# A change to a kernel

A Trainium2 kernel in raw Bass. Each change is traced through the code before it is run; then its result is given, and at the end why.

## The inputs

From the reference program:

~~~python
kernel_name = 'mk_conv_preact_d4_conv_nhwc192_0a1067'
~~~

The reference program's inputs, by name, type and shape:

~~~text
x: float32 [4, 32, 32, 192]
L0_conv_W_in: float32 [192, 768]
L0_conv_conv_w: float32 [384, 1, 3, 3]
L0_conv_conv_b: float32 [384]
L0_conv_W_x: float32 [384, 44]
L0_conv_W_dt: float32 [12, 384]
L0_conv_b_dt: float32 [384]
L0_conv_A_log: float32 [384, 16]
L0_conv_D_param: float32 [384]
L0_conv_W_out: float32 [384, 192]
L0_conv_gamma: float32 [384]
L0_conv_beta: float32 [384]
L1_conv_dw_kernel: float32 [7, 7, 1, 192]
L1_conv_dw_bias: float32 [192]
L1_conv_ln_gamma: float32 [192]
L1_conv_ln_beta: float32 [192]
L1_conv_w0: float32 [192, 768]
L1_conv_b0: float32 [768]
L1_conv_w1: float32 [768, 192]
L1_conv_b1: float32 [192]
L1_conv_gamma: float32 [192]
L2_conv_kernel: float32 [7, 12, 16, 16]
L3_conv_in_proj_w: float32 [899, 192]
L3_conv_conv_w: float32 [512, 1, 3, 3]
L3_conv_conv_b: float32 [512]
L3_conv_dt_bias: float32 [3]
L3_conv_A_log: float32 [12]
L3_conv_Ds: float32 [12]
L3_conv_norm_w: float32 [384]
L3_conv_out_proj_w: float32 [192, 384]
~~~

## The kernel

This version passes the check below. Parts that the changes do not touch are left out, as marked.

~~~python
from contextlib import ExitStack
import concourse.bass as bass
from concourse import mybir
F32 = mybir.dt.float32
BF16 = mybir.dt.bfloat16
U32 = mybir.dt.uint32
ALU = mybir.AluOpType
ACT = mybir.ActivationFunctionType
AX_X = mybir.AxisListType.X
NB, SIDE, C = 4, 32, 192
T = SIDE * SIDE
HALF = 512
CP = 96
CB = C // CP
# ... lines 15 to 17 left out
MLP, MB = 768, 6
K1 = 7
P3, P7 = SIDE + 2, SIDE + K1 - 1
HD, ND = 3, 4
SB = T // 128
# ... lines 23 to 28 left out
TRI = [sum(T - 128 * i for i in range(s)) for s in range(SB + 1)]
# ... lines 30 to 33 left out
TAPS_DVE, TAPS_PE, TAPS_POOL = range(22), range(22, 37), range(37, 49)
TAPS3_DVE, TAPS3_PE = range(4), range(4, 9)
TAPS0_DVE, TAPS0_POOL = range(4), range(4, 9)
FIRST = len(TAPS0_POOL) - 1
PRODUCTS = FIRST + 2 * (len(TAPS_POOL) - 1) + 8 + 6
class Steps:
    def __init__(self, eng, sem, per_image, image):
        self.eng, self.sem, self.per, self.image, self.n = eng, sem, per_image, image, 0
    def done(self, ins):
        ins.then_inc(self.sem, 1)
        self.n += 1
# ... lines 45 to 53 stand in the diff
        def sem(name):
            return ctx.enter_context(nc.semaphore(name))
        WIN = sb("WIN", [CP, CB, 2 * DI])
        CONV0 = sb("CONV0", [128, DB, 9])
        SMALL0 = sb("SMALL0", [128, 5, DB])
        D4 = sb("D4", [128, DB])
        A0 = sb("A0", [128, DB * NS])
        IDENT = sb("IDENT", [128, 128])
        GROUP = sb("GROUP", [CP, CP])
        TRIM = sb("TRIM", [128, 128])
        ONES = sb("ONES", [128, 128])
        SKIP = sb("SKIP", [128, DB, 128])
        GCOL = sb("GCOL", [128, 1])
        MHALF = sb("MHALF", [128, 1])
        MROOT = sb("MROOT", [128, 1])
        EPS5 = sb("EPS5", [128, 1])
        EPS6 = sb("EPS6", [128, 1])
        SMALL3 = sb("SMALL3", [128, 5 + HD + 12 + 12 + DB])
# ... lines 72 to 79 stand in the diff
        XN = STREAM[0:CP, 2 * T:4 * T].rearrange("p (c t) -> p c t", c=CB)
        DTT = STREAM[:, 0:3 * T].rearrange("p (d t) -> p d t", d=DB)
        ST = sb("ST", [CP, CB, 2, 6])
        MV = sb("MV", [CP, CB, 2])
# ... lines 84 to 89 stand in the diff
        XF = area(3072, CB * T, CP).rearrange("p (c t) -> p c t", c=CB)
        XN0 = area(17408, CB * T, CP).rearrange("p (c t) -> p c t", c=CB)
        DTU = area(0, 3 * T).rearrange("p (d t) -> p d t", d=DB)
        U = area(3072, 3 * T).rearrange("p (d t) -> p d t", d=DB)
        DT = area(6144, 3 * T).rearrange("p (d t) -> p d t", d=DB)
        S = area(9216, 12 * T).rearrange("p (d k t) -> p d k t", d=DB, k=4)
# ... lines 96 to 109 left out
        DTR = area(33792, T, RANK + 1)
        BCF = ARENA[32:32 + 2 * NS, 38912:38912 + T]
        Y0 = DTU
# ... lines 113 to 134 stand in the diff
        CCAT = area(5120, 2 * T).rearrange("p (c t) -> p c t", c=2)
        GT = area(7168, TRI[SB])
        DIFF = area(11776, TRI[SB])
# ... lines 138 to 143 left out
        CUMS = area(35352, HD * SB)
# ... lines 145 to 156 left out
        PS = ctx.enter_context(nc.psum_tensor("PS", [128, 8, HALF], F32))
        def banks(first, n=2, p=128):
            return PS[0:p, first:first + n, :].rearrange("p a n -> p (a n)")
        def inner(pad, k, size=P3):
            o = k // 2
            return pad[:, o:o + SIDE, o:o + SIDE]
# ... lines 163 to 169 stand in the diff
            v = (grid, turned)[k % 2](ap)
            return v[:, ::-1, ::-1] if k >= 2 else v
        weights_in = sem("weights_in")
# ... lines 173 to 184 left out
        gn_stats = sem("gn_stats")
        gn_kept = sem("gn_kept")
        gn_sums = sem("gn_sums")
        gn_var = sem("gn_var")
        gn_std = sem("gn_std")
        std_ready = [sem(f"std_ready{i}") for i in range(3)]
        xn_ready = [sem(f"xn_ready{i}") for i in range(4)]
        pads_clear = sem("pads_clear")
# ... lines 193 to 223 left out
        mean_sum = [sem(f"mean_sum{i}") for i in range(2)]
        centered = [sem(f"centered{i}") for i in range(2)]
        squares = [sem(f"squares{i}") for i in range(3)]
        square_sum = [sem(f"square_sum{i}") for i in range(3)]
        z_ready = [sem(f"z_ready{i}") for i in range(2)]
        z_act = [sem(f"z_act{i}") for i in range(2)]
        z_stored = sem("z_stored")
        z_in = sem("z_in")
# ... lines 232 to 237 stand in the diff
        dt3_ready = sem("dt3_ready")
        xbc_ready = sem("xbc_ready")
        softplus_logs3 = sem("softplus_logs3")
# ... lines 241 to 244 left out
        prod_ready = sem("prod_ready")
        prod_used = sem("prod_used")
        pool_conv_done = [sem(f"pool_conv_done{i}") for i in range(4)]
        products_merged = sem("products_merged")
        diags_ready = [sem(f"diags_ready{i}") for i in range(3)]
# ... lines 250 to 272 left out
        y3_ready = sem("y3_ready")
        yacc_added = sem("yacc_added")
        x_final = sem("x_final")
# ... lines 276 to 282 stand in the diff
            eng.sem_inc(settled, 1)
        def stage_end(eng, b, n):
            settle(eng)
            eng.drain().then_inc(stage_done, 1)
            eng.wait_ge(stage_done, b * (5 * STAGES) + 5 * n)
# ... lines 288 to 290 left out
        def _(sp):
            for to, of in WEIGHTS:
                sp.dma_start(whole(to), whole(of)).then_inc(weights_in, 16)
            sp.dma_start(XF[:, :, :], x[0:1].rearrange("o p c t -> (o p) c t")).then_inc(x_in, 16)
            sp.sem_inc(out_written, 16 * CB)
            with sp.Fori(0, NB) as b:
# ... lines 297 to 300 left out
                sp.dma_start(bc_rows[:, :], BCF).then_inc(bc_stored, 16)
# ... lines 302 to 310 left out
                for u in range(UNITS):
                    if u == 2 * NS + 4:
# ... lines 313 to 316 left out
                        for i in range(DB):
                            sp.dma_start(Z0[:, i, :], z_rows[i]).then_inc(z_in, 16)
                        sp.dma_start(WOUT, whole(wout)).then_inc(wout_in, 16)
                        sp.dma_start(X[:, :, :], x[bass.ds(b, 1)].rearrange("o p c t -> (o p) c t")).then_inc(x_in, 16)
                    if u + 2 < UNITS:
# ... lines 322 to 324 left out
                        sp.dma_start(BS[u % 2], bc_rows[n:n + 1, :].to_broadcast([128, T])).then_inc(b_row[u % 2], 16)
                    if u >= 2:
                        sp.wait_ge(cm_ready, b * UNITS + (u - 1))
                        settle(sp)
                    n = NS + u % NS
                    sp.dma_start(CS[:, u % 2, :], bc_rows[n:n + 1, :].to_broadcast([128, T])).then_inc(c_row[u % 2], 16)
# ... lines 331 to 336 stand in the diff
                        settle(sp)
                        sp.dma_start(dt_rows.rearrange("j (s q) -> (j s) q", s=SB), DTC).then_inc(dtc_stored, 16)
                        sp.wait_ge(dtc_stored, b * 16 + 16)
                        settle(sp)
                        for j in range(HD):
                            sp.dma_start(DTROW[:, j, :], dt_rows[j:j + 1, :].to_broadcast([128, T])).then_inc(dt_row[j], 16)
# ... lines 343 to 346 left out
                for c in range(CB):
                    sp.wait_ge(x_final, b * (2 * CB) + 2 * (c + 1))
                    settle(sp)
                    sp.dma_start(out[bass.ds(b, 1)][:, :, c, :].rearrange("o p t -> (o p) t"), X[:, c, :]).then_inc(out_written, 16)
# ... lines 351 to 353 left out
        def _(pool):
            nc.gpsimd.memset(ONES[:, :], 1.0).then_inc(consts_ready, 1)
# ... lines 356 to 359 left out
            nc.gpsimd.memset(EPS6[:, :], 1e-6).then_inc(consts_ready, 1)
            def diagonals(to, w, blocks, taps, p):
                for d in range(blocks):
                    for i, t in enumerate(taps):
                        ins = nc.gpsimd.tensor_scalar(to[:, d, i, :], IDENT[0:p, 0:p], w(d, t), None, ALU.mult)
                return ins
            pool.wait_ge(weights_in, 16 * len(WEIGHTS))
            pool.wait_ge(consts_ready, 10)
            for d in range(DB):
                nc.gpsimd.tensor_scalar(SKIP[:, d, :], IDENT[:, :], D4[:, d:d + 1], None, ALU.mult).then_inc(consts_ready, 1)
            def clear_first_pads():
                nc.gpsimd.memset(PADX[:, :, :, :], 0.0).then_inc(pads_clear, 1)
                diagonals(DIAG0, lambda d, t: CONV0[:, 1, t:t + 1], 1, range(9), 128).then_inc(diags_ready[0], 1)
            clear_first_pads()
            with pool.Fori(0, NB) as b:
                nc.gpsimd.memset(DTR, 1.0).then_inc(ones_row, 1)
                def add_products(to, slots, first, base, n, done):
                    pool.wait_ge(prod_first, b * 5 + first)
                    for i in range(base, base + n):
# ... lines 379 to 385 stand in the diff
                def drive_input(d):
                    if d == 0:
                        pool.wait_ge(dt_ready, b * DB + DB)
                    nc.gpsimd.tensor_tensor(DTU[:, d, :], DT[:, d, :], U[:, d, :], ALU.mult).then_inc(dtu_ready, 1)
                def numerator(u):
# ... lines 391 to 396 left out
                    nc.gpsimd.tensor_tensor(NUM[:, u % 2, :], DTU[:, u // NS, :], BS[u % 2], ALU.mult).then_inc(num_ready, 1)
# ... lines 398 to 401 left out
                for u in range(UNITS):
                    num = NUM[:, u % 2, :]
                    for k in range(4):
# ... lines 405 to 411 left out
                        by = num if k < 2 else NUMT[:, u % 2, :]
                        nc.gpsimd.tensor_tensor(slot, slot, by, ALU.mult).then_inc(drive_ready, 1)
# ... lines 414 to 426 stand in the diff
                diagonals(DIAG3, lambda d, t: CONV3[:, 4, t:t + 1], 1, TAPS3_PE, 128).then_inc(diags_ready[2], 1)
                nc.gpsimd.memset(PAD3[:, :, :, :], 0.0).then_inc(pads_clear, 1)
                stage_end(pool, b, 4)
                add_products(XC[:, 2, :], PROD3, 4, PRODUCTS - 14, 8, pool_conv_done[2])
                add_products(B3, PROD3, 5, PRODUCTS - 6, 6, pool_conv_done[3])
                stage_end(pool, b, 5)
                for j in range(HD):
                    for k in range(1, ND):
# ... lines 435 to 437 left out
                        nc.gpsimd.tensor_copy(grid(XJ[k - 1]), sequence(XC[:, j, :], k)).then_inc(xj_ready, 1)
# ... lines 439 to 442 left out
                stage_end(pool, b, STAGES)
        @block.scalar
        def _(act):
            act.wait_ge(weights_in, 16 * len(WEIGHTS))
# ... lines 447 to 455 stand in the diff
                def softplus(values, biases, scratch, exps_done, done):
                    t1, t2, t3, t4 = scratch[:4]
                    n = values[0].shape[-1]
                    def each(to, func):
                        for i, value in enumerate(values):
                            bias = {} if biases is None else {"bias": biases[:, i:i + 1]}
# ... lines 462 to 465 left out
                    nc.scalar.activation(t4, t1, ACT.Identity, bias=MHALF[:, 0:1], scale=1.0 / 3.0).then_inc(exps_done, 1)
                    each(t3, ACT.Relu)
                    nc.scalar.activation(t2, t1, ACT.Ln, bias=1.0).then_inc(done, 1)
                def layer_std(i, to, first, n, eps):
                    p = to.shape[0]
                    for h in range(2):
                        act.wait_ge(square_sum[i], b * 2 + (h + 1))
                        ins = nc.scalar.activation(to[:, h * HALF:(h + 1) * HALF], PS[0:p, first + h, :], ACT.Ln,
                                                   bias=eps, scale=1.0 / n)
                    st.done(ins)
# ... lines 476 to 494 stand in the diff
                for i in range(DB):
                    act.wait_ge(xval_ready, b * DB + (i + 1))
                    if i == 0:
                        act.wait_ge(pads_clear, b * 4 + 1)
                    nc.scalar.activation(inner(PADX[:, i], 3), grid(banks(2 * i)), ACT.Copy).then_inc(pad_filled, 1)
                act.wait_ge(pad_filled, b * DB + DB)
                products(U[:, 2, :], PROD0, PADX[:, 2], CONV0[:, 2, :], TAPS0_POOL, 3, 0)
                for i in (0, 2, 1):
                    act.wait_ge((conv_done, pe_conv_done[0], conv_done)[i], (b * 2 + 1, b + 1, b * 2 + 2)[i])
                    src = banks(2) if i == 1 else U[:, i, :]
                    nc.scalar.activation(U[:, i, :], src, ACT.Silu, bias=SMALL0[:, 0, i:i + 1]).then_inc(u_ready, 1)
# ... lines 506 to 508 left out
                nc.scalar.activation(DTR[0:RANK, :], banks(6, 2, RANK), ACT.Copy).then_inc(dtr_copied, 1)
                for d in range(DB):
                    act.wait_ge(dtp_ready, b * DB + (d + 1))
                    nc.scalar.activation(SPE[:, d, :], banks(2 + 2 * d), ACT.Abs).then_inc(sp_abs, 1)
# ... lines 513 to 515 left out
                    nc.scalar.activation(SPT[:, d, :], SPE[:, d, :], ACT.Square, bias=MROOT[:, 0:1],
                                         scale=1.0 / ROOT3).then_inc(sp_square, 1)
# ... lines 518 to 539 left out
                def decays(u, c):
# ... lines 541 to 544 left out
                    nc.scalar.activation(banks(2 * c), (DT, DTT)[c][:, u // NS, :], ACT.Exp,
                                         scale=A0[:, u:u + 1]).then_inc(decay_ready, 1)
# ... lines 547 to 553 left out
                def weights(u):
                    for k in (0, 2):
# ... lines 556 to 561 left out
                        nc.scalar.activation(to.rearrange("p k t -> p (k t)"), s.rearrange("p k t -> p (k t)"), ACT.Sigmoid,
                                             bias=GCOL[:, 0:1], scale=A0[:, u:u + 1]).then_inc(weight_ready, 1)
# ... lines 564 to 590 left out
                for h in range(2):
                    for i in range(DB):
                        cols = slice(h * HALF, (h + 1) * HALF)
                        act.wait_ge(centered[0], b * (2 * DB) + (DB * h + i + 1))
                        nc.scalar.activation(SQ0[:, i, cols], Y0[:, i, cols], ACT.Square).then_inc(squares[0], 1)
                for h in range(2):
                    r = R0[:, h * HALF:(h + 1) * HALF]
                    act.wait_ge(square_sum[0], b * 2 + (h + 1))
# ... lines 599 to 610 stand in the diff
                stage_end(act, b, 3)
                group_std(b * 4 + 3)
                stage_end(act, b, 4)
                group_std(b * 4 + 4)
                def fill(i):
                    act.wait_ge(xbc_ready, b * 5 + (i + 1))
                    nc.scalar.activation(inner(PAD3[:, ORDER3[i]], 3), grid(banks(BANK3[i])), ACT.Copy).then_inc(pad3_filled, 1)
# ... lines 618 to 622 left out
                def unmix(d):
                    act.wait_ge(z_ready[1], b * DB + (d + 1))
                    nc.scalar.activation(Z3[:, d, :], banks(4), ACT.Silu).then_inc(z_act[1], 1)
                def input_silu(i):
                    act.wait_ge((conv3_done, conv3_done, pool_conv_done[2])[i], (b * 2 + 1, b * 2 + 2, b + 1)[i])
                    nc.scalar.activation(XC[:, i, :], XC[:, i, :], ACT.Silu, bias=SMALL3[:, i:i + 1]).then_inc(xbc_act, 1)
                def state_silu(i):
# ... lines 630 to 634 left out
                    for k in range(ND):
                        p = slice(64 * (k % 2), 64 * (k % 2) + 64)
                        nc.scalar.activation(cat[p, k // 2, :].rearrange("p (a c) -> p a c", a=SIDE),
                                             sequence(src[p, :], k), ACT.Silu,
                                             bias=SMALL3[p, 3 + i:4 + i]).then_inc(xbc_act, 1)
# ... lines 640 to 666 left out
                for n in range(HEADS):
                    j, k = n // ND, n % ND
                    if k == 0:
                        if n:
                            act.wait_ge(e_ready, b * HEADS + n)
                        for s in range(SB):
                            ins = nc.scalar.activation(DIFF[:, TRI[s]:TRI[s + 1]], CUM[:, j, 128 * s:T], ACT.Relu,
                                                       bias=CUMS[:, j * SB + s:j * SB + s + 1])
# ... lines 675 to 689 left out
        def _(dve):
# ... lines 691 to 701 left out
            def group_sums(st):
                for c in range(CB):
                    ins = v.bn_aggr(MV[:, c, :], ST[:, c].rearrange("p h s -> p (h s)"))
                st.done(ins)
                st.done(v.tensor_tensor(GS[:, :, 1], MV[:, :, 0], MV[:, :, 0], ALU.mult))
                v.tensor_copy(GS[:, :, 0], MV[:, :, 0])
                v.tensor_tensor(GS[:, :, 1], GS[:, :, 1], MV[:, :, 1], ALU.add).then_inc(gn_stats, 1)
# ... lines 709 to 721 left out
            first = Steps(dve, first_steps, 5, 0)
# ... lines 723 to 731 left out
            with dve.Fori(0, NB) as b:
                st = Steps(dve, dve_steps, DVE_STEPS, b)
                def group_norm(layer, to):
                    group_sums(st)
                    group_variance(st, b * 4 + (layer + 1))
                    if layer in (1, 2):
                        dve.wait_ge(pads_clear, b * 4 + (layer + 1))
                    group_apply(st, b * 4 + (layer + 1), X, to, xn_ready[layer])
                def conv(to, acc, pad, w, taps):
                    for t in range(taps):
                        view = pad[:, t // 3:t // 3 + SIDE, t % 3:t % 3 + SIDE]
# ... lines 743 to 819 left out
                def center(i, to, first, n, h):
                    dve.wait_ge(mean_sum[i], b * 2 + (h + 1))
                    for k in range(to.shape[1]):
                        yk = to[:, k, h * HALF:(h + 1) * HALF]
                        ins = v.scalar_tensor_tensor(yk, PS[0:to.shape[0], first + h, :], -1.0 / n, yk, ALU.mult, ALU.add)
                    ins.then_inc(centered[i], 1)
                def normalize(i, to, gamma, r, h):
                    dve.wait_ge(centered[i], b * 2 + (h + 1))
                    dve.wait_ge(std_ready[i], b * 2 + (h + 1))
                    for k in range(to.shape[1]):
                        yk = to[:, k, h * HALF:(h + 1) * HALF]
                        ins = v.scalar_tensor_tensor(yk, yk, gamma[:, k:k + 1], r[:, h * HALF:(h + 1) * HALF], ALU.mult, ALU.mult)
                    st.done(ins)
                for h in range(2):
                    dve.wait_ge(mean_sum[0], b * 2 + (h + 1))
                    for i in range(DB):
                        yi = Y0[:, i, h * HALF:(h + 1) * HALF]
                        v.scalar_tensor_tensor(yi, PS[:, h, :], -1.0 / DI, yi, ALU.mult, ALU.add).then_inc(centered[0], 1)
                dve.wait_ge(z_in, b * (16 * DB) + 16 * DB)
                for h in range(2):
                    half_cols = slice(h * HALF, (h + 1) * HALF)
                    dve.wait_ge(centered[0], b * (2 * DB) + DB * (h + 1))
                    dve.wait_ge(std_ready[0], b * 2 + (h + 1))
# ... lines 843 to 846 left out
                    for i in range(DB):
                        yi = Y0[:, i, half_cols]
                        ins = v.scalar_tensor_tensor(yi, yi, SMALL0[:, 4, i:i + 1], Z0[:, i, half_cols], ALU.add, ALU.mult)
                    ins.then_inc(gated[0], 1)
                dve.wait_ge(x_in, b * 32 + 32)
                for h in range(2):
# ... lines 853 to 898 stand in the diff
                st.done(ins)
                settle(dve)
                stage_end(dve, b, 3)
                group_norm(2, [inner(PAD2[:, c], 3) for c in range(CB)])
# ... lines 903 to 912 left out
                def input_conv(i):
                    dve.wait_ge(pad3_filled, b * 5 + (ORDER3.index(i) + 1))
                    conv(XC[:, i, :], banks(6), PAD3[:, i], CONV3[:, i, :], 9).then_inc(conv3_done, 1)
# ... lines 916 to 921 left out
                def keep_columns(j):
                    dve.wait_ge(cum_turned, b * HD + (j + 1))
                    for h in range(2):
                        at = j * SB + 4 * h
# ... lines 926 to 946 left out
                for t in (7, 8):
                    view = PAD3[:, 3, t // 3:t // 3 + SIDE, t % 3:t % 3 + SIDE]
# ... lines 949 to 966 left out
                def mask(first, last):
                    at = slice(TRI[first], TRI[last + 1])
# ... lines 969 to 972 left out
                for s in range(SB):
                    dve.wait_ge(g_ready, b * SB + (s + 1))
                    g, at = banks(2 * (s % 3)), TRI[s]
# ... lines 976 to 1024 left out
                for c in range(CB):
                    for h in range(2):
                        oc, xc = half(O3, h)[:, c, :], half(X, h)[:, c, :]
# ... lines 1028 to 1034 left out
        def _(pe):
            pe.wait_ge(weights_in, 16 * len(WEIGHTS))
            pe.wait_ge(consts_ready, 10 + DB)
            pe.drain().then_inc(prod_used, 2)
            def group_sums(count):
                pe.wait_ge(gn_stats, count)
                nc.tensor.matmul(PS[0:CP, 0, 0:2 * CB], GROUP[:, :], GS[:, :, :].rearrange("p c s -> p (c s)"),
                                 start=True, stop=True).then_inc(gn_sums, 1)
            group_sums(1)
            with pe.Fori(0, NB) as b:
                def mm(to, w, x, start=True, stop=True):
                    return nc.tensor.matmul(to, w, x, start=start, stop=stop)
                def project(first, p, w, x, kb):
                    for h in range(2):
                        for i in range(kb):
                            ins = mm(PS[0:p, first + h, :], w(i), x(i, h), i == 0, i == kb - 1)
                    return ins
                def cols(ap, h):
# ... lines 1053 to 1060 stand in the diff
                    return ins
                pe.wait_ge(xn_ready[0], b + 1)
                for d in range(DB):
                    project(2 * d, 128, lambda i: WIN[:, i, 128 * d:128 * d + 128],
                            lambda i, h: cols(XN0[:, i, :], h), CB).then_inc(xval_ready, 1)
                pe.wait_ge(diags_ready[0], b + 1)
                pe.wait_ge(pad_filled, b * DB + 2)
                diagonal_conv(2, 128, DIAG0[:, 0], PADX[:, 1], range(9), 3).then_inc(pe_conv_done[0], 1)
# ... lines 1069 to 1075 left out
                for d in range(DB):
                    if d == DB - 1:
                        pe.wait_ge(bc_kept, b + 1)
                    project(2 + 2 * d, 128, lambda i: WDT[:, 128 * d:128 * d + 128], lambda i, h: cols(DTR, h), 1).then_inc(dtp_ready, 1)
# ... lines 1080 to 1116 left out
                for h in range(2):
                    mm(PS[:, h, :], ONES[:, :], cols(Y0[:, DB - 1, :], h), False, True).then_inc(mean_sum[0], 1)
                for h in range(2):
                    for i in range(DB):
                        pe.wait_ge(squares[0], b * (2 * DB) + (DB * h + i + 1))
                        ins = mm(PS[:, 2 + h, :], ONES[:, :], cols(SQ0[:, i, :], h), i == 0, i == DB - 1)
                    ins.then_inc(square_sum[0], 1)
                pe.wait_ge(wout_in, b * 16 + 16)
                for h in range(2):
                    pe.wait_ge(gated[0], b * 2 + (h + 1))
                    for c in range(CB):
                        for i in range(DB):
                            ins = mm(PS[0:CP, 4 + 2 * c + h, :], WOUT[:, i, CP * c:CP * c + CP], cols(Y0[:, i, :], h),
# ... lines 1130 to 1167 stand in the diff
                        for m in range(MB):
                            if c == 0 and h == 0:
                                pe.wait_ge(gelu_done, b * MB + (m + 1))
                            ins = mm(PS[0:CP, 2 * c + h, :], W1[:, m, CP * c:CP * c + CP], cols(G1[:, m, :], h),
# ... lines 1172 to 1175 left out
                pe.wait_ge(xn_ready[2], b + 1)
# ... lines 1177 to 1258 left out
                def outputs(n):
# ... lines 1260 to 1266 left out
                    for h in range(2):
                        for s in range(4 * h + 4):
                            lo = max(HALF * h, 128 * s)
                            at = TRI[s] + lo - 128 * s
# ... lines 1271 to 1303 left out
def kernel(**inputs):
# ... lines 1305 to 1309 left out
    def cols(v, p):
        return np.ascontiguousarray(v.reshape(-1, p).T)
    def rows(w, p):
        return w.reshape(-1, p, w.shape[1]).transpose(1, 0, 2)
# ... lines 1314 to 1319 left out
    h["conv0"] = rows(a["L0_conv_conv_w"].reshape(DI, 9), 128)
    h["small0"] = np.stack([cols(a["L0_conv_" + n], 128) for n in ("conv_b", "b_dt", "D_param", "gamma", "beta")], 1)
    h["alog0"] = rows(a["L0_conv_A_log"], 128).reshape(128, DB * NS)
    wx = np.zeros((DI, 64), np.float32)
    wx[:, :RANK], wx[:, 32:] = a["L0_conv_W_x"][:, :RANK], a["L0_conv_W_x"][:, RANK:]
# ... lines 1325 to 1333 stand in the diff
    grp = 12
    near = np.array([[2, 1], [1, 2], [0, 2], [0, 1], [1, 0], [2, 0]])
    k6, s6 = np.arange(grp) % 6, np.arange(grp) // 6
    sign = np.where(s6 == 0, 1, -1)
    act = (k6[:, None] + sign[:, None] * np.arange(6)[None, :]) % 6
    mult = (k6[:, None] + sign[:, None] * k6[None, :]) % 6 + 6 * (s6[:, None] ^ s6[None, :])
    py, px = np.ones((grp, 7), int), np.ones((grp, 7), int)
# ... lines 1341 to 1351 left out
    def doubled(v):
        return np.concatenate([v[:DI], v[DI:DI + 64], v[DI:DI + 64], v[DI + 64:], v[DI + 64:]], 0)
    h["conv3"] = rows(doubled(a["L3_conv_conv_w"].reshape(DI + 128, 9)), 128)
    h["small3"] = np.concatenate([cols(doubled(a["L3_conv_conv_b"]), 128), on_all(a["L3_conv_dt_bias"]), on_all(a["L3_conv_A_log"]),
                                  on_all(a["L3_conv_Ds"]), cols(a["L3_conv_norm_w"], 128)], 1)
# ... lines 1357 to 1367 stand in the diff
    args.append(nc.dram_tensor("out_x", (NB, CP, CB, T), F32, kind="ExternalOutput").ap())
    args.append(nc.dram_tensor("bc_rows", (2 * NS, T), F32, kind="Internal").ap())
    args.append(nc.dram_tensor("z_rows", (DB, 128, T), F32, kind="Internal").ap())
    args.append(nc.dram_tensor("dt_rows", (HD, T), F32, kind="Internal").ap())
# ... lines 1372 to 1375 left out
~~~

## The check

Each version is built for the chip and then run in the instruction-level simulator with its race detector on. The run must end, and the outputs must be finite and agree with the reference within bounds. A version can fail by a data race, a semaphore race, a deadlock, NaN or inf, wrong values, a read of memory that it has not written, or a refusal by the build. The simulator fills memory that was never written with NaN and refuses most reads of bytes that still belong to an earlier tile. The race detector takes semaphore waits and drains, with what follows from them, as order. Queue order serves between TensorE's matmuls and transposes, except in the row-tile case below; on another engine it does not order a compute instruction's write after an earlier compute instruction's read, whatever the distance. It also counts as data races, when nothing orders them, two engines on one PSUM bank and 32-partition quadrant, reads included; two matmuls from different row tiles of one tiling mode into one bank and quadrant; and two Pool instructions in which different Q7 cores both read or both write the same 16 partitions, the cores being counted from each operand's start partition. A wait on an engine's compute instruction covers its earlier compute instructions. Most reads of SBUF or PSUM bytes last written under another tensor's name are refused, padding included.

## Change 1, to the kernel above

~~~diff
--- before.py
+++ after.py
@@ -45,9 +45,9 @@
         self.eng.wait_ge(self.sem, self.image * self.per + self.n)
     def end(self):
         assert self.n == self.per, (self.sem, self.n)
-ACT_STEPS, DVE_STEPS, STAGES = 6, 84, 6
+ACT_STEPS, DVE_STEPS, STAGES = 6, 83, 6
 def build(nc, x, win, conv0, small0, alog0, wx, wdt, wout, dw1, small1, w0, b0, w1, ke,
-          win3, conv3, small3, wz3, wout3, wdt3, ident, group, tri, out, bc_rows, z_rows, dt_rows):
+          win3, conv3, small3, wz3, wout3, wdt3, ident, group, group1, sides, tri, out, bc_rows, z_rows, dt_rows):
     with ExitStack() as ctx:
         def sb(name, shape, dt=F32):
             return ctx.enter_context(nc.sbuf_tensor(name, shape, dt))
@@ -72,8 +72,8 @@
         CONV3 = sb("CONV3", [128, 5, 9])
         A3 = sb("A3", [128, 12])
         DSUM = sb("DSUM", [128, HD])
-        SMALL1 = sb("SMALL1", [CP, 5, CB])
-        DW1 = sb("DW1", [CP, CB, K1 * K1])
+        SMALL1 = sb("SMALL1", [128, 5, CB])
+        DW1 = sb("DW1", [128, CB, K1 * K1])
         B0 = sb("B0", [128, MB])
         STREAM = sb("STREAM", [128, 4 * T])
         X = STREAM[0:CP, 0:2 * T].rearrange("p (c t) -> p c t", c=CB)
@@ -84,6 +84,8 @@
         GS = sb("GS", [CP, CB, 2])
         GM = sb("GM", [CP, CB, 2])
         GV = sb("GV", [CP, CB, 2])
+        GM1 = sb("GM1", [128, CB, 2])
+        GV1 = sb("GV1", [128, CB, 2])
         ARENA = sb("ARENA", [128, 45568])
         def area(at, n, p=128):
             return ARENA[0:p, at:at + n]
@@ -113,22 +115,29 @@
         SQ0 = area(9216, 3 * T).rearrange("p (d t) -> p d t", d=DB)
         Z0 = area(12288, 3 * T).rearrange("p (d t) -> p d t", d=DB)
         R0 = area(23360, T)
-        W0 = area(33400, CB * MLP, CP).rearrange("p (c n) -> p c n", c=CB)
+        W0 = area(27288, 3 * MLP).rearrange("p (c n) -> p c n", c=3)
+        GROUP1 = area(29700, CB * CB * 128, CP).rearrange("p (c d q) -> p c d q", c=CB, d=CB)
+        SIDES = area(30300, CB * 128).rearrange("p (h q) -> p h q", h=CB)
         W1 = area(34936, MB * C).rearrange("p (m n) -> p m n", m=MB)
         KE = area(36088, CB * 7 * C, CP).rearrange("p (c k n) -> p c k n", c=CB, k=7)
         WIN3 = area(38776, CB * 640, CP).rearrange("p (c n) -> p c n", c=CB)
         WZ3 = area(40824, CB * DI, CP).rearrange("p (c n) -> p c n", c=CB)
         WDT3 = area(42504, CB * HD, CP).rearrange("p (c n) -> p c n", c=CB)
         WOUT3 = area(41592, DB * C).rearrange("p (d n) -> p d n", d=DB)
-        PAD1 = area(24400, CB * P7 * P7, CP).rearrange("p (c h w) -> p c h w", c=CB, h=P7)
-        Y1 = area(2888, CB * T, CP).rearrange("p (c t) -> p c t", c=CB)
-        SQ1 = area(4936, CB * T, CP).rearrange("p (c t) -> p c t", c=CB)
-        R1 = area(6984, T, CP)
+        ROWS1 = (SIDE, SIDE // 2)
+        KEPT = SIDE // 2 + 3
+        XS1 = (area(30600, T), area(31624, KEPT * SIDE))
+        PADS1 = area(24400, (P7 + SIDE // 2 + 6) * P7)
+        PAD1 = (PADS1[:, 0:P7 * P7].rearrange("p (h w) -> p h w", w=P7),
+                PADS1[:, P7 * P7:].rearrange("p (h w) -> p h w", w=P7))
+        Y1 = (area(2888, T), area(3912, HALF))
+        SQ1 = (area(4936, T), area(5960, HALF))
+        R1 = area(6984, T)
         G1 = area(8008, MB * T).rearrange("p (m t) -> p m t", m=MB)
         O1 = area(4936, CB * T, CP).rearrange("p (c t) -> p c t", c=CB)
-        PROD1 = area(19264, 2 * T, CP).rearrange("p (s t) -> p s t", s=2)
-        YP1 = area(21312, CB * T, CP).rearrange("p (c t) -> p c t", c=CB)
-        DIAG1 = area(16192, CB * len(TAPS_PE) * CP, CP).rearrange("p (c k q) -> p c k q", c=CB, q=CP)
+        DIAG1 = area(15936, CB * len(TAPS_PE) * 128).rearrange("p (c k q) -> p c k q", c=CB, q=128)
+        PROD1 = area(19776, 2 * T).rearrange("p (s t) -> p s t", s=2)
+        YP1 = (area(21824, T), area(22848, HALF))
         PAD2 = area(0, CB * P3 * P3, CP).rearrange("p (c h w) -> p c h w", c=CB, h=P3)
         XC = area(0, 3 * T).rearrange("p (d t) -> p d t", d=DB)
         BCAT = area(3072, 2 * T).rearrange("p (c t) -> p c t", c=2)
@@ -163,7 +172,7 @@
         def half(ap, h):
             return ap[:, :, h * HALF:(h + 1) * HALF]
         def grid(ap):
-            return ap.rearrange("p (h w) -> p h w", h=SIDE)
+            return ap.rearrange("p (h w) -> p h w", w=SIDE)
         def turned(ap):
             return ap.rearrange("p (h w) -> p w h", h=SIDE)
         def sequence(ap, k):
@@ -232,6 +241,8 @@
         gated = [sem(f"gated{i}") for i in range(2)]
         scaled = sem("scaled")
         layer_out = [sem(f"layer_out{i}") for i in range(4)]
+        x1_ready = sem("x1_ready")
+        split_in = sem("split_in")
         ln1_ready = sem("ln1_ready")
         hidden_ready = sem("hidden_ready")
         gelu_done = sem("gelu_done")
@@ -276,7 +287,7 @@
         WEIGHTS = [(WIN, win), (CONV0, conv0), (SMALL0, small0), (A0, alog0),
                    (IDENT, ident), (GROUP, group), (TRIM, tri), (SMALL3, small3), (CONV3, conv3),
                    (SMALL1, small1), (DW1, dw1), (B0, b0)]
-        LATE = [(W0, w0), (W1, w1), (KE, ke), (WIN3, win3), (WZ3, wz3), (WOUT3, wout3), (WDT3, wdt3)]
+        LATE = [(W0, w0), (W1, w1), (KE, ke), (WIN3, win3), (WZ3, wz3), (WOUT3, wout3), (WDT3, wdt3), (GROUP1, group1), (SIDES, sides)]
         def whole(ap):
             return ap[tuple(slice(None) for _ in ap.shape)]
         def settle(eng):
@@ -331,6 +342,17 @@
                 stage_end(sp, b, 1)
                 for to, of in LATE:
                     sp.dma_start(to, whole(of)).then_inc(late_weights_in, 16)
+                for h in range(2):
+                    sp.wait_ge(x1_ready, b * (2 * CB) + CB * (h + 1))
+                    settle(sp)
+                    lower, upper = ((0, HALF), (HALF - 3 * SIDE, HALF)) if h == 0 else ((HALF, HALF + 3 * SIDE), (HALF, T))
+                    shift = HALF - 3 * SIDE
+                    sp.dma_start(XS1[0][0:CP, h * HALF:(h + 1) * HALF], X[:, 0, h * HALF:(h + 1) * HALF]).then_inc(split_in, 16)
+                    sp.dma_start(XS1[0][CP:128, h * HALF:(h + 1) * HALF],
+                                 X[0:128 - CP, 1, h * HALF:(h + 1) * HALF]).then_inc(split_in, 16)
+                    sp.dma_start(XS1[1][0:64, lower[0]:lower[1]], X[128 - CP:CP, 1, lower[0]:lower[1]]).then_inc(split_in, 16)
+                    sp.dma_start(XS1[1][64:128, upper[0] - shift:upper[1] - shift],
+                                 X[128 - CP:CP, 1, upper[0]:upper[1]]).then_inc(split_in, 16)
                 for n in range(2, STAGES):
                     if n == 5:
                         sp.wait_ge(dtc_ready, b + 1)
@@ -379,7 +401,7 @@
                         pool.wait_ge(prod_ready, b * PRODUCTS + (i + 1))
                         if i > base:
                             pool.wait_ge(prod_used, b * PRODUCTS + (i + 2))
-                        nc.gpsimd.tensor_tensor(to, to, slots[:, i % 2, :], ALU.add).then_inc(prod_used, 1)
+                        nc.gpsimd.tensor_tensor(to, to, slots[:, i % 2, 0:to.shape[-1]], ALU.add).then_inc(prod_used, 1)
                     pool.wait_ge(prod_used, b * PRODUCTS + (base + n + 2))
                     pool.sem_inc(done, 1)
                 add_products(U[:, 2, :], PROD0, 1, 0, FIRST, pool_conv_done[0])
@@ -414,13 +436,13 @@
                         if k == 1 and u + 1 < UNITS and u + 1 not in ON_VECTOR:
                             numerator(u + 1)
                 stage_end(pool, b, 1)
-                nc.gpsimd.memset(PAD1[:, :, :, :], 0.0).then_inc(pads_clear, 1)
-                diagonals(DIAG1, lambda d, t: DW1[:, d, t:t + 1], CB, TAPS_PE, CP).then_inc(diags_ready[1], 1)
+                nc.gpsimd.memset(PADS1, 0.0).then_inc(pads_clear, 1)
+                diagonals(DIAG1, lambda d, t: DW1[:, d, t:t + 1], CB, TAPS_PE, 128).then_inc(diags_ready[1], 1)
                 stage_end(pool, b, 2)
                 nc.gpsimd.memset(PAD2[:, :, :, :], 0.0).then_inc(pads_clear, 1)
                 for c in range(CB):
                     m = len(TAPS_POOL) - 1
-                    add_products(YP1[:, c, :], PROD1, 2 + c, FIRST + m * c, m, pool_conv_done[1])
+                    add_products(YP1[c], PROD1, 2 + c, FIRST + m * c, m, pool_conv_done[1])
                 stage_end(pool, b, 3)
                 pool.wait_ge(xn_ready[2], b + 1)
                 settle(pool)
@@ -447,9 +469,9 @@
             act.wait_ge(consts_ready, 6)
             nc.scalar.activation(A0[:, :], A0[:, :], ACT.Exp).then_inc(a_exp_done, 1)
             nc.scalar.activation(A3[:, :], SMALL3[:, 8:20], ACT.Exp).then_inc(a_exp_done, 1)
-            def group_std(count):
+            def group_std(count, of=GV):
                 act.wait_ge(gn_var, count)
-                nc.scalar.activation(GV[:, :, 0], GV[:, :, 0], ACT.Sqrt, bias=EPS5[0:CP, 0:1]).then_inc(gn_std, 1)
+                nc.scalar.activation(of[:, :, 0], of[:, :, 0], ACT.Sqrt, bias=EPS5[0:of.shape[0], 0:1]).then_inc(gn_std, 1)
             group_std(1)
             with act.Fori(0, NB) as b:
                 st = Steps(act, act_steps, ACT_STEPS, b)
@@ -476,19 +498,15 @@
                     for h in range(2):
                         th = to[:, h * HALF:(h + 1) * HALF]
                         nc.scalar.activation(th, th, ACT.Exp, scale=-0.5).then_inc(std_ready[i], 1)
-                def square(i, to, of):
-                    for h in range(2):
-                        act.wait_ge(centered[i], b * 2 + (h + 1))
-                        nc.scalar.activation(half(to, h), half(of, h), ACT.Square).then_inc(squares[i], 1)
                 def product(to, slots, pad, w, taps, k, base, i):
                     t = taps[i]
-                    view = pad[:, t // k:t // k + SIDE, t % k:t % k + SIDE]
+                    view = pad[:, t // k:t // k + to.shape[-1] // SIDE, t % k:t % k + SIDE]
                     if i == 0:
                         nc.scalar.activation(grid(to), view, ACT.Copy, scale=w[:, t:t + 1]).then_inc(prod_first, 1)
                         return
                     n = base + i - 1
                     act.wait_ge(prod_used, b * PRODUCTS + (n + 1))
-                    nc.scalar.activation(grid(slots[:, n % 2, :]), view, ACT.Copy, scale=w[:, t:t + 1]).then_inc(prod_ready, 1)
+                    nc.scalar.activation(grid(slots[:, n % 2, 0:to.shape[-1]]), view, ACT.Copy, scale=w[:, t:t + 1]).then_inc(prod_ready, 1)
                 def products(to, slots, pad, w, taps, k, base):
                     for i in range(len(taps)):
                         product(to, slots, pad, w, taps, k, base, i)
@@ -599,12 +617,16 @@
                     st.done(nc.scalar.activation(r, PS[:, 2 + h, :], ACT.Ln, bias=EPS5[:, 0:1], scale=1.0 / DI))
                     nc.scalar.activation(r, r, ACT.Exp, scale=-0.5).then_inc(std_ready[0], 1)
                 stage_end(act, b, 2)
-                group_std(b * 4 + 2)
+                group_std(b * 4 + 2, GV1)
                 act.wait_ge(xn_ready[1], b + 1)
                 for c in range(CB):
-                    products(YP1[:, c, :], PROD1, PAD1[:, c], DW1[:, c, :], TAPS_POOL, K1, FIRST + (len(TAPS_POOL) - 1) * c)
-                square(1, SQ1, Y1)
-                layer_std(1, R1, 2, C, EPS6[0:CP, 0:1])
+                    products(YP1[c], PROD1, PAD1[c], DW1[:, c, :], TAPS_POOL, K1, FIRST + (len(TAPS_POOL) - 1) * c)
+                act.wait_ge(centered[1], b * 2 + 1)
+                nc.scalar.activation(SQ1[0][:, 0:HALF], Y1[0][:, 0:HALF], ACT.Square).then_inc(squares[1], 1)
+                act.wait_ge(centered[1], b * 2 + 2)
+                nc.scalar.activation(SQ1[1], Y1[1], ACT.Square).then_inc(squares[1], 1)
+                nc.scalar.activation(SQ1[0][:, HALF:T], Y1[0][:, HALF:T], ACT.Square).then_inc(squares[1], 1)
+                layer_std(1, R1, 2, C, EPS6[:, 0:1])
                 for m in range(MB):
                     act.wait_ge(hidden_ready, b * MB + (m + 1))
                     nc.scalar.activation(G1[:, m, :], banks(4 + 2 * (m % 2)), ACT.Gelu, bias=B0[:, m:m + 1]).then_inc(gelu_done, 1)
@@ -853,46 +875,80 @@
                     half_cols = slice(h * HALF, (h + 1) * HALF)
                     for c in range(CB):
                         dve.wait_ge(layer_out[0], b * (2 * CB) + (CB * h + c + 1))
-                        ins = v.tensor_tensor(X[:, c, half_cols], X[:, c, half_cols], PS[0:CP, 4 + 2 * c + h, :], ALU.add)
-                    st.done(ins)
+                        v.tensor_tensor(X[:, c, half_cols], X[:, c, half_cols], PS[0:CP, 4 + 2 * c + h, :],
+                                        ALU.add).then_inc(x1_ready, 1)
+                    dve.wait_ge(x1_ready, b * (2 * CB) + CB * (h + 1))
+                    settle(dve)
                     for c in range(CB):
                         ins = statistics(c, h)
                 st.done(ins)
                 settle(dve)
                 stage_end(dve, b, 2)
-                group_norm(1, [inner(PAD1[:, c], K1) for c in range(CB)])
+                group_sums(st)
+                dve.wait_ge(gn_sums, b * 4 + 2)
+                v.tensor_copy(GM1[:, :, :].rearrange("p c s -> p (c s)"), PS[:, 0, 0:2 * CB]).then_inc(gn_kept, 1)
+                dve.wait_ge(gn_kept, b * 4 + 2)
+                st.done(v.tensor_tensor(GV1[:, :, 0], GM1[:, :, 0], GM1[:, :, 0], ALU.mult))
+                v.tensor_tensor(GV1[:, :, 0], GM1[:, :, 1], GV1[:, :, 0], ALU.subtract).then_inc(gn_var, 1)
+                dve.wait_ge(gn_std, b * 4 + 2)
+                st.done(v.reciprocal(GV1[:, :, 0], GV1[:, :, 0]))
+                dve.wait_ge(pads_clear, b * 4 + 2)
+                dve.wait_ge(split_in, b * 128 + 128)
+                for to, of, p, c in ((PAD1[0][:, 3:3 + SIDE, 3:3 + SIDE], XS1[0], slice(0, 128), 0),
+                                     (PAD1[1][0:64, 3:3 + KEPT, 3:3 + SIDE], XS1[1][0:64], slice(0, 64), 1),
+                                     (PAD1[1][64:128, 0:KEPT, 3:3 + SIDE], XS1[1][64:128], slice(64, 128), 1)):
+                    ins = v.tensor_scalar(to, grid(of), GM1[p, c, 0:1], GV1[p, c, 0:1], ALU.subtract, ALU.mult)
+                ins.then_inc(xn_ready[1], 1)
                 dve.wait_ge(xn_ready[1], b + 1)
                 taps = CB * len(TAPS_DVE)
                 for t in TAPS_DVE:
                     for c in range(CB):
-                        view = PAD1[:, c, t // K1:t // K1 + SIDE, t % K1:t % K1 + SIDE]
-                        acc, w = grid(banks(2 * c, 2, CP)), DW1[:, c, t:t + 1]
+                        view = PAD1[c][:, t // K1:t // K1 + ROWS1[c], t % K1:t % K1 + SIDE]
+                        acc, w = grid(banks(2 * c, 2 - c)), DW1[:, c, t:t + 1]
                         if t == 0:
                             ins = v.tensor_scalar(acc, view, w, SMALL1[:, 0, c:c + 1], ALU.mult, ALU.add)
                         else:
                             dve.wait_ge(tap_done, b * taps + (CB * t + c - 1))
-                            out = grid(Y1[:, c, :]) if t == TAPS_DVE[-1] else acc
+                            out = grid(Y1[c]) if t == TAPS_DVE[-1] else acc
                             ins = v.scalar_tensor_tensor(out, view, w, acc, ALU.mult, ALU.add)
                         ins.then_inc(tap_done, 1)
                 for c in range(CB):
                     dve.wait_ge(tap_done, b * taps + (taps - CB + c + 1))
                     dve.wait_ge(pe_conv_done[1], b * CB + (c + 1))
-                    ins = v.tensor_tensor(Y1[:, c, :], banks(4 + 2 * c, 2, CP), Y1[:, c, :], ALU.add)
+                    ins = v.tensor_tensor(Y1[c], banks(4 + 2 * c, 2 - c), Y1[c], ALU.add)
                 ins.then_inc(ln1_ready, 1)
                 dve.wait_ge(ln1_ready, b * 3 + 1)
+                def side(h):
+                    return slice(64 * h, 64 * h + 64)
+                def columns(h):
+                    return slice(h * HALF, (h + 1) * HALF)
+                def center1(y, mean):
+                    return v.scalar_tensor_tensor(y, mean, -1.0 / C, y, ALU.mult, ALU.add)
+                dve.wait_ge(mean_sum[1], b * 2 + 1)
+                center1(Y1[0][:, 0:HALF], PS[:, 0, :]).then_inc(centered[1], 1)
+                dve.wait_ge(mean_sum[1], b * 2 + 2)
                 for h in range(2):
-                    center(1, Y1, 0, C, h)
-                for h in range(2):
-                    normalize(1, Y1, SMALL1[:, 1, :], R1, h)
-                    for c in range(CB):
-                        yc = Y1[:, c, h * HALF:(h + 1) * HALF]
-                        ins = v.tensor_scalar(yc, yc, SMALL1[:, 2, c:c + 1], None, ALU.add)
-                    ins.then_inc(ln1_ready, 1)
+                    center1(Y1[1][side(h), :], PS[side(h), h, :])
+                center1(Y1[0][:, HALF:T], PS[:, 1, :]).then_inc(centered[1], 1)
+                def scale1(y, p, c, h):
+                    return v.scalar_tensor_tensor(y, y, SMALL1[p, 1, c:c + 1], R1[p, columns(h)], ALU.mult, ALU.mult)
+                def shift1(y, c):
+                    return v.tensor_scalar(y, y, SMALL1[:, 2, c:c + 1], None, ALU.add)
+                dve.wait_ge(centered[1], b * 2 + 2)
+                dve.wait_ge(std_ready[1], b * 2 + 1)
+                scale1(Y1[1][0:64, :], side(0), 1, 0)
+                st.done(scale1(Y1[0][:, 0:HALF], slice(0, 128), 0, 0))
+                shift1(Y1[0][:, 0:HALF], 0)
+                dve.wait_ge(std_ready[1], b * 2 + 2)
+                st.done(scale1(Y1[1][64:128, :], side(1), 1, 1))
+                shift1(Y1[1], 1).then_inc(ln1_ready, 1)
+                st.done(scale1(Y1[0][:, HALF:T], slice(0, 128), 0, 1))
+                shift1(Y1[0][:, HALF:T], 0).then_inc(ln1_ready, 1)
                 for c in range(CB):
                     for h in range(2):
                         xc, oc = half(X, h)[:, c, :], half(O1, h)[:, c, :]
                         dve.wait_ge(layer_out[1], b * (2 * CB) + (2 * c + h + 1))
-                        st.done(v.tensor_scalar(oc, PS[0:CP, 2 * c + h, :], SMALL1[:, 3, c:c + 1], SMALL1[:, 4, c:c + 1],
+                        st.done(v.tensor_scalar(oc, PS[0:CP, 2 * c + h, :], SMALL1[0:CP, 3, c:c + 1], SMALL1[0:CP, 4, c:c + 1],
                                                 ALU.add, ALU.mult))
                         st.done(v.tensor_tensor(xc, xc, oc, ALU.add))
                         ins = statistics(c, h)
@@ -1053,8 +1109,8 @@
                     return ap[:, h * HALF:(h + 1) * HALF]
                 def sums(first, p, of, kb):
                     return project(first, p, lambda i: ONES[0:p, 0:p], lambda i, h: cols(of(i), h), kb)
-                def diagonal_conv(first, p, diag, pad, taps, k, last=True):
-                    for h in range(2):
+                def diagonal_conv(first, p, diag, pad, taps, k, last=True, halves=2):
+                    for h in range(halves):
                         for i, t in enumerate(taps):
                             view = pad[:, 16 * h + t // k:16 * h + t // k + 16, t % k:t % k + SIDE]
                             ins = mm(PS[0:p, first + h, :], diag[:, i, :], view, i == 0, last and i == len(taps) - 1)
@@ -1130,38 +1186,41 @@
                                      i == 0, i == DB - 1)
                         ins.then_inc(layer_out[0], 1)
                 stage_end(pe, b, 2)
-                def half_sums(first, p, of, kb, h):
-                    for i in range(kb):
-                        ins = mm(PS[0:p, first + h, :], ONES[0:p, 0:p], cols(of[:, i, :], h), i == 0, i == kb - 1)
-                    return ins
-                def means_and_squares(n, p, of, squared, kb):
-                    for h in range(2):
-                        half_sums(0, p, of, kb, h).then_inc(mean_sum[n], 1)
-                    for h in range(2):
-                        pe.wait_ge(squares[n], b * 2 + (h + 1))
-                        half_sums(2, p, squared, kb, h).then_inc(square_sum[n], 1)
                 pe.wait_ge(late_weights_in, b * (16 * len(LATE)) + 16 * len(LATE))
-                group_sums(b * 4 + 2)
+                pe.wait_ge(gn_stats, b * 4 + 2)
+                for d in range(CB):
+                    for c in range(CB):
+                        ins = mm(PS[:, 0, 2 * d:2 * d + 2], GROUP1[:, c, d, :], GS[:, c, :], c == 0, c == CB - 1)
+                ins.then_inc(gn_sums, 1)
                 pe.wait_ge(xn_ready[1], b + 1)
                 pe.wait_ge(diags_ready[1], b + 1)
                 for c in range(CB):
-                    diagonal_conv(4 + 2 * c, CP, DIAG1[:, c], PAD1[:, c], TAPS_PE, K1, False)
+                    diagonal_conv(4 + 2 * c, 128, DIAG1[:, c], PAD1[c], TAPS_PE, K1, False, 2 - c)
                 for c in range(CB):
                     pe.wait_ge(pool_conv_done[1], b * CB + (c + 1))
-                    for h in range(2):
-                        ins = mm(PS[0:CP, 4 + 2 * c + h, :], IDENT[0:CP, 0:CP], cols(YP1[:, c, :], h), False, True)
+                    for h in range(2 - c):
+                        ins = mm(PS[:, 4 + 2 * c + h, :], IDENT[:, :], cols(YP1[c], h), False, True)
                     ins.then_inc(pe_conv_done[1], 1)
                 pe.wait_ge(ln1_ready, b * 3 + 1)
-                means_and_squares(1, CP, Y1, SQ1, CB)
+                for h in range(2):
+                    mm(PS[:, h, :], ONES[:, :], cols(Y1[0], h), True, False)
+                    mm(PS[:, h, :], SIDES[:, h, :], Y1[1], False, True).then_inc(mean_sum[1], 1)
+                pe.wait_ge(squares[1], b * 3 + 1)
+                mm(PS[:, 2, :], ONES[:, :], cols(SQ1[0], 0), True, False)
+                pe.wait_ge(squares[1], b * 3 + 2)
+                mm(PS[:, 2, :], SIDES[:, 0, :], SQ1[1], False, True).then_inc(square_sum[1], 1)
+                pe.wait_ge(squares[1], b * 3 + 3)
+                mm(PS[:, 3, :], SIDES[:, 1, :], SQ1[1], True, False)
+                mm(PS[:, 3, :], ONES[:, :], cols(SQ1[0], 1), False, True).then_inc(square_sum[1], 1)
                 for m in range(MB):
                     if m >= 2:
                         pe.wait_ge(gelu_done, b * MB + (m - 1))
                     for h in range(2):
                         if m == 0:
                             pe.wait_ge(ln1_ready, b * 3 + (h + 2))
-                        for i in range(CB):
-                            ins = mm(PS[:, 4 + 2 * (m % 2) + h, :], W0[:, i, 128 * m:128 * m + 128], cols(Y1[:, i, :], h),
-                                     i == 0, i == CB - 1)
+                        at = slice(128 * m, 128 * m + 128)
+                        mm(PS[:, 4 + 2 * (m % 2) + h, :], W0[:, 0, at], cols(Y1[0], h), True, False)
+                        ins = mm(PS[:, 4 + 2 * (m % 2) + h, :], W0[:, 1 + h, at], Y1[1], False, True)
                     ins.then_inc(hidden_ready, 1)
                 for c in range(CB):
                     for h in range(2):
@@ -1325,9 +1384,12 @@
     h["wx"] = rows(wx, 128)
     h["wdt"] = np.concatenate([a["L0_conv_W_dt"], a["L0_conv_b_dt"].reshape(1, -1)], 0)
     h["wout"] = rows(a["L0_conv_W_out"], 128)
-    h["dw1"] = rows(a["L1_conv_dw_kernel"].reshape(K1 * K1, C).T, CP)
-    h["small1"] = np.stack([cols(a["L1_conv_" + n], CP) for n in ("dw_bias", "ln_gamma", "ln_beta", "b1", "gamma")], 1)
-    h["w0"] = rows(a["L1_conv_w0"], CP)
+    split = np.concatenate([np.arange(128), np.arange(128, C), np.arange(128, C)])
+    h["dw1"] = rows(a["L1_conv_dw_kernel"].reshape(K1 * K1, C).T[split], 128)
+    h["small1"] = np.stack([cols(a["L1_conv_" + n][split], 128) for n in ("dw_bias", "ln_gamma", "ln_beta")]
+                           + [np.pad(cols(a["L1_conv_" + n], CP), ((0, 128 - CP), (0, 0))) for n in ("b1", "gamma")], 1)
+    h["w0"] = np.zeros((128, 3, MLP), np.float32)
+    h["w0"][:, 0], h["w0"][:64, 1], h["w0"][64:, 2] = a["L1_conv_w0"][:128], a["L1_conv_w0"][128:], a["L1_conv_w0"][128:]
     h["b0"] = cols(a["L1_conv_b0"], 128)
     h["w1"] = rows(a["L1_conv_w1"], 128)
     k2 = a["L2_conv_kernel"]
@@ -1357,11 +1419,14 @@
     h["wout3"] = rows(a["L3_conv_out_proj_w"].T, 128)
     h["ident"] = np.eye(128, dtype=np.float32)
     h["group"] = (np.kron(np.eye(CP // 6), np.ones((6, 6))) / 6).astype(np.float32)
+    same = np.kron(np.eye(C // 6), np.ones((6, 6))) / 6
+    h["group1"] = same.astype(np.float32)[:, split].reshape(CB, CP, CB, 128).transpose(1, 0, 2, 3)
+    h["sides"] = np.repeat(np.kron(np.eye(2), np.ones((64, 1)))[:, :, None], 128, 2).astype(np.float32)
     h["tri"] = np.triu(np.ones((128, 128), np.float32))
     nc = bacc.Bacc("TRN2", target_bir_lowering=False, num_devices=1)
     arrays, args = {}, []
     for name in ("x", "win", "conv0", "small0", "alog0", "wx", "wdt", "wout", "dw1", "small1", "w0", "b0", "w1", "ke",
-                 "win3", "conv3", "small3", "wz3", "wout3", "wdt3", "ident", "group", "tri"):
+                 "win3", "conv3", "small3", "wz3", "wout3", "wdt3", "ident", "group", "group1", "sides", "tri"):
         v = np.ascontiguousarray(h[name])
         arrays[f"in_{name}"] = v
         args.append(nc.dram_tensor(f"in_{name}", v.shape, mb.dt.from_np(v.dtype), kind="ExternalInput").ap())
~~~

### Trace

1. The hunks, in order.
 - `DVE_STEPS` goes from 84 to 83, and `group1` and `sides` become arguments.
 - `SMALL1` and `DW1` grow to 128 partitions; `GM1` and `GV1` are new.
 - Arena: `W0`, `GROUP1`, `SIDES`, `XS1`, `PADS1`/`PAD1`, `Y1`, `SQ1`, `R1`, `DIAG1`, `PROD1` and `YP1` are re-placed.
 - `grid` fixes w instead of h; semaphores `x1_ready` and `split_in` are new; `LATE` has 9 entries.
 - SP: eight split DMAs per image.
 - Pool: `PADS1` memset, 128-wide diagonals, sized `add_products`.
 - ACT: `group_std(of)`, `square` removed, sized products, three squares.
 - DVE: `x1_ready`, an inline group norm, a conv over split tiles, centre, scale and shift.
 - PE: `GROUP1` matmuls, `halves`, banks 4 to 6, `SIDES` sums, a three-block `W0`.
 - Host: `split`, `w0`, `group1`, `sides`.

2. Arena arithmetic, in words.
 - `DIAG1` 15936+3840=19776; `PROD1` to 21824; `YP1` to 22848 and 23360; `R0` 23360 to 24384.
 - `PADS1` 24400+60·38=26680; `W0` 27288+2304=29592; `GROUP1` 29700 to 30212; `SIDES` 30300 to 30556; `XS1` 30600 to 31624 and on to 31624+608=32232.
 - `Y1` 2888 to 4424, `SQ1` 4936 to 6472, `R1` 6984 to 8008, `G1` from 8008.
 - The new buffers do not overlap one another. `PAD2` ends at 2312, below `Y1`.

3. Do early writes land on live stage 1-2 data? `DIAG1`, `PADS1` and `LATE` are written after `stage_end(..., 1)`, while `Y0` (0 to 3072), `SQ0` (9216 to 12288), `Z0` (12288 to 15360) and `R0` are live. None of these is hit. The declaration of `WOUT` is left out. A place for its 576 words exists at 15360 to 15936, exactly below the new `DIAG1`, but this is not proof. That one line stays open.

4. Split DMAs.
 - h=0: `lower` is (0,512) and `upper` is (416,512), with shift 416, so the upper part lands in columns 0:96.
 - h=1: `lower` is (512,608) and `upper` is (512,1024), landing in 96:608.
 - Both sides of `XS1[1]` are therefore fully written over 608 columns. The lower side holds image rows 0 to 18 and the upper side rows 13 to 31.
 - Channels: `X[0:32, 1]` fills partitions 96 to 127 of `XS1[0]`, giving channels 0 to 127. `X[32:96, 1]` gives 128 to 191. This matches `split`.

5. Are those DMAs ordered? Each X add does `.then_inc(x1_ready, 1)`, four per image, and SP waits for b·4+2 and b·4+4. Eight DMAs of 16 make 128, and DVE waits for `b * 128 + 128`. The Trainium skill's DMA page says that only a full count shows landed data. The wait is for the total of all eight, so no partial mix can satisfy it. The later X write (`xc + oc`) follows that wait on DVE, so the DMA reads of X are finished by then.

6. Can SP block? It issues `LATE`, then waits for `x1_ready`. DVE reaches it through `layer_out[0]`, which needs `wout_in` and `z_in`; both loads were issued earlier, inside the unit loop. DVE does not wait for `split_in` before stage 2 ends. No cycle forms.

7. Step count. Removed: two `st.done` on the X add, and two in `normalize`. Added: three on `scale1`. The inline norm uses two in `group_sums`, one on the square and one on the reciprocal. The old helpers' bodies are left out. `Steps(dve, first_steps, 5, 0)` fits a statistics step plus four, so the norm would be unchanged at four. The net is -2+1=-1, and 83 agrees.

8. Group statistics. `GROUP1[:, c, d, :]` is [96,128] and `GS[:, c, :]` is [96,2], with output in bank 0, columns 2d:2d+2. Does the d=1 `start` damage d=0? It clears the bits of the bank, not the data, and the d=0 group is already complete. The PSUM page supports that. `same[:, split]` reshaped to (2,96,2,128) and transposed gives [p,c,d,q], as the view expects. `GM1` is copied in full; the `gn_kept` wait covers the RAW and also the later DVE write to bank 0. `GV1[:, :, 1]` is never read. ACT takes `GV1` after `gn_var`, and DVE resumes after `gn_std`.

9. Pads. `PADS1` is memset whole, then `pads_clear` b·4+2 is awaited. The lower side writes rows 3 to 21 of 22, the upper side rows 0 to 18, leaving rows 19 to 21 zero. Output rows 0 to 15 need -3 to 18, and rows 16 to 31 need 13 to 34. Both are right. The scalars share the operand's start partition 64. The last of the three writes carries `xn_ready[1]`, which covers the earlier two.

10. Conv on DVE.
 - t=0: c=0 uses banks 0 and 1, c=1 bank 2 only (16×32).
 - t=10, c=1 waits for b·44+20, which is tap 9 of c=1. t=21 writes `Y1[c]`. The add waits for 43 or 44, so Y1 is complete.
 - PE: c=0 fills banks 4 and 5, c=1 bank 6 through `halves` 2-c, then adds `YP1` with start False into the same banks. Engines stay on different banks.

11. Products. ACT writes `slots[:, n % 2, 0:512]` for c=1 and Pool reads the same width. Counts remain `FIRST + 11*c`. Other callers pass T-wide targets as printed. Pool operands all start at partition 0.

12. Layer-norm sums. Bank h gets ONES·Y1[0] and `SIDES[:, h]`·Y1[1], with SIDES selecting 64 partitions. DVE centres the first half after `mean_sum` 1, touching columns that PE has finished with. `Y1[1]` is centred only after 2, when both PE reads are done. ACT squares: one after `centered` 1, two after 2, so 3 per image. PE waits b·3+1, +2 and +3. Bank 2 closes before bank 3 opens.

13. Scale and shift. Does `shift1(Y1[1], 1)` see both scaled sides? The lower side was scaled before two `st.done` waits, the upper in the second. Closed. ACT's square reads precede `std_ready` on its queue, and a wait covers earlier instructions. `ln1_ready` goes to b·3+2 with Y1[0] first half and all Y1[1], then +3. PE reads exactly those. `W0` blocks 1 and 2 are zero on the other side, so finite Y1 adds nothing. Both SBUF inputs start in one quadrant, as the VectorE page wants.

14. Removed helpers `square` and `means_and_squares` index `centered` and `mean_sum`, which have two entries. A layer-3 use with index 2 was impossible. `half_sums` could only be called from left-out PE lines, which is open. SBUF growth is only GM1 and GV1, 32 bytes of data a partition; the total is not formed here.

15. Weighing: no printed line breaks order, values or shape. The riskiest new access is the DVE read of `XS1`, closed by `dve.wait_ge(split_in, b * 128 + 128)`. What remains open is the unseen neighbours of the moved arena areas. The forecast is a pass.

Verdict before the run: it passes the check (chance of passing: 83 in 100).

### Result

The version passed the check. It also gave the right result on a Trainium2 chip.

## Why change 1 passed

A near version failed with a data race:

~~~text
RaceCondition: Serialization hazard (Pool instruction with Q7 core 4 writing SBUF partitions 64-79 then Pool instruction with Q7 core 0 writing SBUF partitions 64-79): the earlier instruction is Pool instruction #254 and engine Pool is only synchronized with Pool instructions through #253 when the current instruction issues; two Q7 cores both reading, or both writing, the same 16 SBUF partitions at the same time can corrupt data and hang the Pool engine (seen on trn2 hardware). Make the Pool engine wait for the earlier instruction's completion before it issues the current one.
Earlier instruction:
[cut]
~~~

From that version to this one (the hunks that bear on the fault; 4 others are left out):

~~~diff
--- before.py
+++ after.py
@@ -289,5 +288,5 @@
                    (IDENT, ident), (GROUP, group), (TRIM, tri), (SMALL3, small3), (CONV3, conv3),
                    (SMALL1, small1), (DW1, dw1), (B0, b0)]
-        LATE = [(W0, w0), (W1, w1), (KE, ke), (WIN3, win3), (WZ3, wz3), (WOUT3, wout3), (WDT3, wdt3), (GROUP1, group1)]
+        LATE = [(W0, w0), (W1, w1), (KE, ke), (WIN3, win3), (WZ3, wz3), (WOUT3, wout3), (WDT3, wdt3), (GROUP1, group1), (SIDES, sides)]
         def whole(ap):
             return ap[tuple(slice(None) for _ in ap.shape)]
@@ -439,7 +438,4 @@
                 stage_end(pool, b, 1)
                 nc.gpsimd.memset(PADS1, 0.0).then_inc(pads_clear, 1)
-                for h in range(2):
-                    for p in range(2):
-                        nc.gpsimd.memset(SIDES[64 * p:64 * p + 64, h, :], float(p == h)).then_inc(sides_ready, 1)
                 diagonals(DIAG1, lambda d, t: DW1[:, d, t:t + 1], CB, TAPS_PE, 128).then_inc(diags_ready[1], 1)
                 stage_end(pool, b, 2)
~~~

The easiest place to break was filling `SIDES`, whose two 64-partition halves hold different values. This version takes the whole array from the host through the LATE entry `(SIDES, sides)`. PE waits for `16 * len(LATE)` on `late_weights_in` before any matmul that reads it, and no Pool instruction writes `SIDES`.

The near version filled it on Pool with `nc.gpsimd.memset(SIDES[64 * p:64 * p + 64, h, :], float(p == h))`. The deciding rule is the checker's, stated in the check and the message: Q7 cores are counted from the operand's start partition, and two cores may not both write the same 16 partitions unordered. For p = 1 the operand starts at 64, so core 0 writes partitions 64-79. A 128-partition write starting at 0 gives them to core 4. The message has exactly core 4 then core 0 on 64-79, with Pool synchronized only through #253 and not #254. The pair is likely the `PADS1` memset and the first memset with p = 1, since nothing between them waits.

In the passing version the Pool writes printed around that place, the `PADS1` memset and `DIAG1`, start at partition 0 and span 128 partitions, so each core keeps its own 16. The version also gave the right result on the chip.

The trace in hindsight. The forecast was right. Step 11 came nearest to the decisive point with "Pool operands all start at partition 0", though it looked only at the products and never named the Q7-core rule or asked how `SIDES` gets filled. The wait on `late_weights_in` that covers `SIDES`, `W0` and `GROUP1` was not cited. Step 3 left `WOUT` and its neighbours open, step 7 used unseen helper bodies, and step 14 left unseen PE callers and the SBUF total open; the passing run settles these for this version.

To carry over. When a change fills different partition ranges of a tile with Pool instructions, count the Q7 cores from each operand's start partition and look for a completion wait after any neighbouring Pool instruction whose start differs. Loading the constant by DMA under an existing wait avoids the question.
